# A change to a kernel

A Trainium2 kernel in raw Bass for eight cores. Each change is traced through the code before it is run; then its result is given, and at the end why.

## The inputs

From the reference program:

~~~python
kernel_name = 'mk_seq_preln_d1_jaxref_1024_ed2715'
def setup_inputs(seed: int = 0):
    np.random.seed(seed)
    _w = jnp.asarray
    def _L0_attn_setup():
        import jax, jax.numpy as jnp
        import numpy as np
        B, S, E, H = (2, 2048, 1024, 16)
        D = E // H
        key = jax.random.key(seed)
        ks = jax.random.split(key, 8)
        hidden_states = jax.random.normal(ks[0], (B, S, E), dtype=jnp.float32)
        Wq = jax.random.normal(ks[1], (E, E), dtype=jnp.float32) * 0.02
        Wk = jax.random.normal(ks[2], (E, E), dtype=jnp.float32) * 0.02
        Wv = jax.random.normal(ks[3], (E, E), dtype=jnp.float32) * 0.02
        bq = jnp.zeros((E,), jnp.float32)
        bk = jnp.zeros((E,), jnp.float32)
        bv = jnp.zeros((E,), jnp.float32)
        eye = jnp.eye(E, dtype=jnp.float32)
        Wfq = eye + jax.random.normal(ks[4], (E, E), dtype=jnp.float32) * 0.02
        Wfk = eye + jax.random.normal(ks[5], (E, E), dtype=jnp.float32) * 0.02
        bfq = jnp.zeros((E,), jnp.float32)
        bfk = jnp.zeros((E,), jnp.float32)
        return dict(hidden_states=hidden_states, Wq=Wq, bq=bq, Wk=Wk, bk=bk, Wv=Wv, bv=bv, Wfq=Wfq, bfq=bfq, Wfk=Wfk, bfk=bfk)
    _L0_attn_in = _L0_attn_setup()
    def _L0_ffn_setup():
        import jax, jax.numpy as jnp
        import numpy as np
        HIDDEN = 1024
        INNER = 4096
        def _weight_quant(w):
            scale = 1.0 / jnp.clip(jnp.mean(jnp.abs(w)), 1e-05)
            wq = jnp.clip(jnp.round(w * scale), -1.0, 1.0) / scale
            return w + jax.lax.stop_gradient(wq - w)
        def _act_quant(x):
            scale = 127.0 / jnp.clip(jnp.max(jnp.abs(x), axis=-1, keepdims=True), 1e-05)
            xq = jnp.clip(jnp.round(x * scale), -128.0, 127.0) / scale
            return x + jax.lax.stop_gradient(xq - x)
        def _bitlinear(x, w):
            return jnp.einsum('bsi,oi->bso', _act_quant(x), _weight_quant(w))
        key = jax.random.key(seed)
        k0, k1, k2, k3 = jax.random.split(key, 4)
        x = jax.random.normal(k0, (4, 2048, HIDDEN), dtype=jnp.float32)
        w_gate = jax.random.normal(k1, (INNER, HIDDEN), dtype=jnp.float32) / np.sqrt(HIDDEN)
        w_up = jax.random.normal(k2, (INNER, HIDDEN), dtype=jnp.float32) / np.sqrt(HIDDEN)
        w_down = jax.random.normal(k3, (HIDDEN, INNER), dtype=jnp.float32) / np.sqrt(INNER)
        return {'x': x, 'w_gate': w_gate, 'w_up': w_up, 'w_down': w_down}
    _L0_ffn_in = _L0_ffn_setup()
    _d = {
        "L0_attn_hidden_states": _L0_attn_in["hidden_states"],
        "L0_attn_Wq": _L0_attn_in["Wq"],
        "L0_attn_bq": _L0_attn_in["bq"],
        "L0_attn_Wk": _L0_attn_in["Wk"],
        "L0_attn_bk": _L0_attn_in["bk"],
        "L0_attn_Wv": _L0_attn_in["Wv"],
        "L0_attn_bv": _L0_attn_in["bv"],
        "L0_attn_Wfq": _L0_attn_in["Wfq"],
        "L0_attn_bfq": _L0_attn_in["bfq"],
        "L0_attn_Wfk": _L0_attn_in["Wfk"],
        "L0_attn_bfk": _L0_attn_in["bfk"],
        "L0_ffn_w_gate": _L0_ffn_in["w_gate"],
        "L0_ffn_w_up": _L0_ffn_in["w_up"],
        "L0_ffn_w_down": _L0_ffn_in["w_down"],
    }
    _x0 = _d["L0_attn_hidden_states"]
    _d["L0_attn_hidden_states"] = jax.random.normal(jax.random.fold_in(jax.random.key(seed), 1), (4, 4096, 1024), dtype=_x0.dtype)
    del _x0
    return _d
~~~

## The kernel

This version passes the check below. Parts that the changes do not touch are left out, as marked.

~~~python
import numpy as np
import ml_dtypes
import concourse.bass as bass
import concourse.mybir as mybir
from concourse.bass_utils import run_bass_kernel_spmd
from contextlib import ExitStack
F32 = mybir.dt.float32
F16 = mybir.dt.float16
BF16 = mybir.dt.bfloat16
I32 = mybir.dt.int32
F8 = mybir.dt.float8e4
AX = mybir.AxisListType.X
ALU = mybir.AluOpType
ACTF = mybir.ActivationFunctionType
bfd = ml_dtypes.bfloat16
D = 1024
CH = D // 128
DI = 4096
NPAIR = 8
PSTR = 130
EPS = 1e-5
TQ = 16
TKV = 32
NQ = TQ * 128
ROUND32 = 12582912.0
ROUND16 = 1536.0
DEFER = 5
NE = 8
NWST = 4
NWF = 3
NP1 = 10
NTAIL = 4
NRET = 3
NPRE = 3
LAG = 3
NXF = 6
class Queue:
    def __init__(self, e, sems):
        self.e, self.sems, self.met, self.held, self.n = e, sems, {}, None, 0
    def wait_ge(self, name, value):
        if value <= self.met.get(name, 0):
            return
        self.met[name] = value
        if self.held:
            self.e.wait_ge(*self.held)
        self.held = (self.sems[name], value)
    def put(self, inst, done=None, by=1):
        if self.held:
            inst.wait_op(self.held[0], self.held[1], "sem-ge")
            self.held = None
        if done:
            inst.then_inc(self.sems[done], by)
        return inst
    def tick(self, inst, own):
        self.put(inst, own)
        self.n += 1
        return self.n
    def after(self, own, n):
        self.wait_ge(own, n)
SEMS = """
ids b8 bfk bfq bv dX0 dX1 dX2 dX3 dF4 dF5
dS0 dS1 dS2 dS3 dS4 dS5 dS6 dS7 dW0 dW1 dW2 dW3
dR013 dR014 dR015 dR113 dR114 dR115 dE0 dE1 dE2 dE3 dE4 dL0 dL1
dH0 dH1 dG00 dG01 dG02 dG10 dG11 dG12 dY0 dY1 dY2 dY3 dY4 dY5
XT V CK BK K KV Q CQ MN ctx AT G U down
dve memset mv XH XTe VRv CKv castv TK MK TQ MQ rz CQe BKe brep msum mean scale
deq kvsv rden cm x2 mv2 xc r2 mxr f2 sgu aqT h hmx hs hc y
act r r2a VRa CKa casta EK VE VC EQ unit kvsa aq16 silu hq
xb usc hr
""".split()
def build_nc():
    nc = bass.Bass("TRN2", target_bir_lowering=False,
                   dynamic_dma_scratch_size=1024)
    def ext(name, shape, dt=F32):
        return nc.dram_tensor(name, shape, dt, kind="ExternalInput")
# ... lines 76 to 82 left out
    y_out = nc.dram_tensor("y", [NQ, D], F32, kind="ExternalOutput")
    s_eq = nc.dram_tensor("s_eq", [TQ * D, 128], BF16, kind="Internal")
    s_hq = nc.dram_tensor("s_hq", [TQ * DI, 128], BF16, kind="Internal")
    top = [1152]
    def region(size):
        top[0] += size
        assert top[0] <= 229344, top[0]
        return top[0] - size
    def sb(name, n, dt, off):
        return nc.alloc_sbuf_tensor_at(name, [128, n], dt, offset=off)
    rSM = region(4352)
    rWG, rWU, rWC = region(32768), region(32768), region(32768)
    rWV, rXR, rLG = region(16384), region(16384), region(8192)
    rXT, rXH, rVS = region(16384), region(6144), region(4160)
    rBB, rKV, rTM = region(8192), region(2112), region(4096)
    rBV, rEL, rWS = region(4096), region(2048), region(8192 * NWST)
    rHQ = region(4096)
    rJK = rSM + 2304
    identb = sb("identb", 128, BF16, rSM)
    identh = sb("identh", 128, F16, rSM + 256)
    ones = sb("ones", 128, F32, rSM + 512)
    b8 = sb("b8", 2 * CH, F32, rSM + 1024)
    cst = sb("cst", 8, F32, rSM + 1088)
    absc = sb("absc", 48, F32, rSM + 1152)
    msum = sb("msum", 16, F32, rSM + 1344)
    bnst = sb("bnst", 4 * 12, F32, rSM + 1408)
    mv = sb("mv", 4 * 2, F32, rSM + 1600)
    rr = sb("rr", 4, F32, rSM + 1632)
    nm = sb("nm", 8, F32, rSM + 1664)
    zk = sb("zk", 2, F32, rSM + 1696)
    rz = sb("rz", 2, F32, rSM + 1728)
    ks = sb("ks", 8, F32, rSM + 1760)
    rden = sb("rden", 16, F32, rSM + 1792)
    bn2 = sb("bn2", 12, F32, rSM + 1856)
    mv2 = sb("mv2", 2, F32, rSM + 1920)
    l2 = sb("l2", 16, F32, rSM + 1952)
    hmx = sb("hmx", 8, F32, rSM + 2016)
    hsc = sb("hsc", 32, F32, rSM + 2176)
    nw = sb("nw", 2, F32, rSM + 2112)
    lnv = sb("lnv", 4, F32, rSM + 2144)
    wnat = sb("wnat", CH * D, BF16, rWG)
    wfT = sb("wfT", CH * D, BF16, rWG + 16384)
    wg8 = sb("wg8", CH * DI, F8, rWG)
    stage = sb("stage", 8 * D, F32, rWU)
# ... lines 127 to 131 left out
    vra = sb("vra", 4 * D, F32, rWC)
    vrb = [sb(f"vrb{k}", D, F32, o) for k, o in enumerate(
        [rLG + 4096, rBV, rTM, rBB + 4096])]
    hmid = sb("hmid", DI, F32, rWV)
    xr = sb("xr", 4 * D, F32, rXR)
    lg = sb("lg", 2 * D, F32, rLG)
    hqs = sb("hqs", DI, BF16, rLG)
    xTs = [sb(f"xT{k}", D, BF16, o) for k, o in enumerate(
        [rXT, rXT + 2048, rXT + 4096, rXT + 6144, rXT + 8192, rXT + 10240,
         rHQ, rHQ + 2048])]
    eqs = [sb(f"eq{k}", D, BF16, o) for k, o in enumerate(
        [rHQ, rXT + 10240, rXT + 12288, rXT + 14336, rHQ + 2048])]
    NEQ = len(eqs)
    brep = sb("brep", 2 * CH * 128, BF16, rXT + 12288)
    silu = sb("silu", 2 * 512, F32, rXT + 8192)
    hqTa = sb("hqTa", DI, BF16, rXT)
    hqTb = sb("hqTb", DI, BF16, rBB)
    hqTc = sb("hqTc", 2 * D, BF16, rXT + 12288)
    hqTd = sb("hqTd", 2 * D, BF16, rHQ)
    xhs = [sb("xh", D, BF16, rXH), sb("xh_odd", D, BF16, rXH + 2048)]
    ek = sb("ek", 2 * D, BF16, rXH + 2048)
    aqT = sb("aqT", 2 * D, BF16, rXH)
    aq16 = sb("aq16", D, F16, rXH + 4096)
    vst = sb("vst", 2 * NPAIR * PSTR, BF16, rVS)
    eld = [sb("eld0", D, BF16, rEL), sb("eld1", D, BF16, rVS)]
    bkc = sb("bkc", D, F32, rBB)
# ... lines 158 to 165 left out
    def hqT_at(t, c):
        if t % 3 < 2:
            b = (hqTa, hqTb)[t % 3]
        else:
            b, c = (hqTc, hqTd)[c // 16], c % 16
        return b, c * 128
    def xf(t, a=0, b=D):
        s = t % NXF
        r = xr if s < 4 else xr2
        s = s % 4
        return r[:, s * D + a:s * D + b]
    def xh_of(i):
        return xhs[i % 2 if i < NE else 0]
    def xT_of(i):
        return xTs[i if i < NE else (i - NE) % 5]
    def vraw(i):
        return vra[:, i * D:(i + 1) * D] if i < 4 else vrb[i - 4][...]
    st = ExitStack()
    ps = st.enter_context(nc.psum_tensor("ps", [128, 4096], F32))
    S = {n: st.enter_context(nc.semaphore(n)) for n in SEMS}
    AB = [ps[:, 0:1024], ps[:, 1024:2048]]
    G = [ps[:, 0:512], ps[:, 512:1024]]
    U = [ps[:, 1024:1536], ps[:, 1536:2048]]
    T = ps[:, 2048:2560]
    Tb, Th = T.bitcast(BF16), T.bitcast(F16)
    KB = [ps[:, 2560:3072], ps[:, 3072:3584], ps[:, 3584:4096]]
    def bank4(i):
        return ps[:, 1024 * i:1024 * i + 512].bitcast(BF16)
    wnat3 = wnat[...].rearrange("p (j d) -> p j d", d=D)
    def rows(name, j, dst):
        return (name, j, w_in[name].ap()[j * 128:(j + 1) * 128, :],
                lambda s: s, dst[:, j * D:(j + 1) * D])
    def block(b, h):
        return ("wk", 2 * b + h,
                w_in["wk"].ap()[h * 512:(h + 1) * 512,
                                b * 256:(b + 1) * 256]
                .rearrange("(j p) c -> p j c", p=128),
                lambda s: s.rearrange("p (j c) -> p j c", c=256),
                wnat3[:, 4 * h:4 * h + 4, b * 256:(b + 1) * 256])
# ... lines 205 to 209 left out
    NC = len(pieces)
    NV = 24
    piece_no = {(c[0], c[1]): n for n, c in enumerate(pieces)}
    EARLY = (NV, NV + 1, NV + 2, NV + 4)
    def slot_of(n):
        return stage[:, (n % 8) * D:(n % 8 + 1) * D]
    def on_dve(n):
        return n >= 8 and (n % 2 == 0 if n < NV else n % 4 != 3)
# ... lines 218 to 221 left out
    def cast_of(name, j):
        return cast_at[piece_no[name, j]]
    WI = [wg_in, wu_in, wd_in]
    def unit_src(w, u):
        if w < 2:
            c, h = u // 2, u % 2
            return WI[w].ap()[c * 128:(c + 1) * 128, h * 2048:(h + 1) * 2048]
        return wd_in.ap()[u * 256:(u + 1) * 256, :].rearrange(
            "(c p) i -> p c i", p=128)
    def unit_dst(w, u):
        return (wg8, wu8, wd8)[w][:, u * 2048:(u + 1) * 2048]
# ... lines 233 to 240 left out
    NA = len(units)
    units += [(1, 2, u) for u in range(NP1, 16)] + [(2, 2, u) for u in range(16)]
    unit_no = {k: n for n, k in enumerate(units)}
    NU = len(units)
# ... lines 245 to 247 left out
    slot_len = [4 + (4 if i >= NE else 0) +
                (4 if i in cq_slot or TQ <= i < TKV - DEFER else 0)
                for i in range(TKV - 2)]
    slot_units = {i: [] for i in range(TKV)}
    for n in range(NPRE, NA):
        want = sum(slot_len[:4]) + (n + 1 - NPRE) * sum(slot_len[4:]) / (
            NA - NPRE)
        slot_units[next(i for i in range(TKV - 2) if sum(
            slot_len[:i + 1]) >= want - 1e-6)].append(n)
    slot_of_unit = {n: i for i, l in slot_units.items() for n in l}
    mean_at = {slot_of_unit[unit_no[1, w, 15]] + 2: w for w in range(2)}
    ffn_units = {}
    n1 = NA
    n1 += NTAIL
    for t, at_oc in enumerate([(1, 2, 5, 6, 7), (2, 3, 4, 5, 6, 7), (2, 3, 4, 5, 6, 7), (2,)]):
        ffn_units[t] = {oc: n1 + k for k, oc in enumerate(at_oc)}
        n1 += len(at_oc)
    assert n1 == NU
    wslot_of, k = [], 0
    for n, (p_, w, u) in enumerate(units):
        if w < 2 and u in kept:
            wslot_of.append(None)
        else:
# ... lines 271 to 287 left out
    def wslot(n):
        s = wslot_of[n]
        if s is None:
            k = units[n][2] - 16 + NRET
            return keep[units[n][1]][:, k * 2048:(k + 1) * 2048]
        return wst[:, s * 2048:(s + 1) * 2048]
    def start_unit(q, n):
        p_, w, u = units[n]
        dst = wslot(n)
        if w == 2:
            dst = dst.rearrange("p (c i) -> p c i", i=D)
        if wslot_of[n] is None:
            if w == 0:
                q.wait_ge("CQ", 9)
            else:
                q.wait_ge(*cast_at[NC - 1])
                q.wait_ge(*cast_at[NC - 2])
        elif prev_in_slot[n] is not None:
            q.wait_ge("unit", prev_in_slot[n] + 1)
        q.put(q.e.dma_start(dst, unit_src(w, u)), loaded[n][0], 16)
# ... lines 308 to 321 left out
    seq.append(("Q", late_q[2]))
    bank_of = {k: n % 2 for n, k in enumerate(seq)}
    bank_of["Q", late_q[3]], bank_of["Q", late_q[4]] = 0, 1
    def raw_done(i):
        return ("VRv", 1) if i == 2 else ("VRa", i + 1 if i < 2 else i)
    def cke_done(m):
        return ("CKv" if m % 2 == 0 else "CKa", m // 2 + 1)
    def x_done(i):
        return f"dX{i % 4}", 16 * (i // 4 + 1)
    def x2in_done(t):
        s = t % NXF
        return ((f"dX{s}", 16 * (8 + t // NXF + 1)) if s < 4 else
                (f"dF{s}", 16 * (t // NXF + 1)))
    def y_done(t):
        return f"dY{t % NXF}", 16 * (t // NXF + 1)
    def eqs_done(t):
        return f"dE{t % NEQ}", 16 * (t // NEQ + 1)
    def eld_done(t):
        return f"dL{t % 2}", 16 * (t // 2 + 1)
    def ctx_bank(t, part):
        return KB[part] if t <= LAG + 1 else (KB[0], T, KB[0])[part]
    lg1 = lg[:, D:2 * D]
    lq_at = {t: lg1 for t in range(TQ - DEFER + 1)}
    lq_at[late_q[1]] = lg[:, 0:D]
    lq_at[late_q[2]] = hmid[:, 2 * D:3 * D]
    lq_at[late_q[3]] = lg1
    lq_at[late_q[4]] = hmid[:, 3 * D:4 * D]
    def xsrc(i):
        t, src = (i, x_oth) if i < TQ else (i - TQ, x_own)
        return src.ap()[t * 128:(t + 1) * 128, :]
    def tensor(e):
# ... lines 353 to 355 left out
        def product(key, lhs, rhs, freed):
            b = bank_of[key]
            pe.wait_ge(*free[b])
            free[b] = freed
            for h in range(2):
                for c in range(CH):
                    pe.put(e.matmul(AB[b][:, 512 * h:512 * h + 512], lhs(c),
                                    rhs[:, c * D + 512 * h:c * D + 512 * h + 512],
                                    start=(c == 0), stop=(c == CH - 1)),
                           key[0] if h == 1 and c == CH - 1 else None)
        def x_lhs(i):
            x = xT_of(i)
            return lambda c: x[:, c * 128:c * 128 + 128]
        def col_lhs(m):
            return lambda c: wnat[:, c * D + m * 128:c * D + m * 128 + 128]
        def brep_lhs(k):
            return lambda c: brep[:, k * D + c * 128:k * D + c * 128 + 128]
        def transposes(i, out):
            pe.wait_ge("XH", i + 1)
            pe.wait_ge("ids", 32)
            for c in range(CH):
                pe.put(e.transpose(out[:, c * 128:(c + 1) * 128],
                                   xh_of(i)[:, c * 128:(c + 1) * 128], identb[...]),
                       "XT" if c == CH - 1 else None)
        def v4(i, j):
            pe.wait_ge("XTe", i + 1)
            pe.wait_ge(*cast_of("wvT", j))
            for h in range(2):
                pe.put(e.matmul(
                    ps[:, 1024 * i + 512 * h:1024 * i + 512 * h + 512],
                    xT_of(i)[:, j * 128:j * 128 + 128],
                    wv[:, j * D + 512 * h:j * D + 512 * h + 512],
                    start=(j == 0), stop=(j == CH - 1)),
                    "V" if h == 1 and j == CH - 1 else None)
        def xt(i):
            pe.wait_ge(*t_free[0])
            transposes(i, Tb)
            t_free[0] = ("XTe", i + 1)
# ... lines 394 to 406 left out
        def k_(i):
            pe.wait_ge("XTe", i + 1)
            pe.wait_ge(*cke_done(7))
            pe.wait_ge(*cke_done(6))
            product(("K", i), x_lhs(i), wck, ("TK", i + 1))
        def v_(i):
            pe.wait_ge("XTe", i + 1)
            product(("V", i), x_lhs(i), wv,
                    raw_done(i) if i < NE else ("VC", i + 1))
        def q_(t):
            pe.wait_ge("CQe", 8)
            product(("Q", t), x_lhs(TQ + t), wcq, ("TQ", t + 1))
        def mean(w):
            pe.wait_ge("msum", order_of_scale[w])
            pe.wait_ge(*t_free[0])
            pe.put(e.matmul(T[:, 0:1], ones[...], msum[:, w:w + 1], start=True,
                            stop=True), "MN")
            t_free[0] = ("mean", order_of_scale[w])
# ... lines 425 to 485 left out
        q_(late_q[1])
        def ctx(t, part, bank):
            prs = range(3 * part, min(3 * part + 3, NPAIR))
            pe.wait_ge("kvsv", 1)
            pe.wait_ge("kvsa", 1)
            pe.wait_ge(*eld_done(t))
            for k, pr in enumerate(prs):
                pe.put(e.matmul(
                    bank[:, PSTR * k:PSTR * k + PSTR],
                    eld[t % 2][:, pr * 128:pr * 128 + 128],
                    kvs[:, pr * PSTR:pr * PSTR + PSTR],
                    start=(k == 0), stop=(pr in (2, 5, 7))),
                    "ctx" if pr in (2, 5, 7) else None)
        def aq_transposes(t):
            pe.wait_ge(*t_free[0])
            pe.wait_ge("aq16", t + 1)
            for c in range(CH):
                pe.put(e.transpose(Th[:, c * 128:(c + 1) * 128],
                                   aq16[:, c * 128:(c + 1) * 128], identh[...]),
                       "AT" if c == CH - 1 else None)
            t_free[0] = ("aqT", t + 1)
        def down(t, h):
            if t:
                pe.wait_ge("y", 2 * (t - 1) + h + 1)
            else:
                pe.wait_ge("cm", 3 * (LAG + 1) + 2 + h)
            for c in range(32):
                b, o = hqT_at(t, c)
                pe.wait_ge(f"dG{c // 16}{t % 3}", 16 * (t // 3 + 1))
                pe.wait_ge("unit", unit_no[2, 2, c // 2] + 1)
                pe.put(e.matmul(
                    KB[1 + h], b[:, o:o + 128],
                    wd8[:, c * D + 512 * h:c * D + 512 * h + 512],
                    start=(c == 0), stop=(c == 31)),
                    "down" if c == 31 else None)
        def half(t, oc, out, w8, done):
            a = aqT[:, (t % 2) * D:(t % 2 + 1) * D]
            for c in range(CH):
                pe.put(e.matmul(
                    out, a[:, c * 128:c * 128 + 128],
                    w8[:, c * DI + 512 * oc:c * DI + 512 * oc + 512],
                    start=(c == 0), stop=(c == CH - 1)),
                    done if c == CH - 1 else None)
        for p in range(3):
            ctx(0, p, KB[p])
        q_(late_q[2])
        q_(late_q[3])
        q_(late_q[4])
        aq_transposes(0)
        for t in range(TQ):
            if 0 < t <= LAG:
                pe.wait_ge("cm", 3 * t + 3)
                for k in range(3):
                    ctx(t + 1, k, KB[k])
            for oc in range(8):
                b = oc % 2
                k = 8 * t + oc
# ... lines 543 to 548 left out
                half(t, oc, G[b], wg8, "G")
                if k < 2:
                    pe.wait_ge("TQ", late_q[4] + 1)
                else:
                    pe.wait_ge("h", k - 1)
                half(t, oc, U[b], wu8, "U")
                if t == 0 and oc == 4:
                    mean(2)
                if oc == 0 and (t == 0 or LAG < t < TQ - 1):
                    pe.wait_ge("cm", 3 * t + 3)
                    ctx(t + 1, 0, KB[0])
                    if t == 0:
                        ctx(t + 1, 1, KB[1])
                        ctx(t + 1, 2, KB[2])
                    else:
                        pe.wait_ge(*t_free[0])
                        ctx(t + 1, 1, T)
                        t_free[0] = ("cm", 3 * (t + 1) + 2)
                if LAG < t < TQ - 1 and oc == 1:
                    pe.wait_ge("cm", 3 * (t + 1) + 1)
                    ctx(t + 1, 2, KB[0])
                if t + 1 < TQ and oc == 6:
                    aq_transposes(t + 1)
            if t >= LAG:
                down(t - LAG, 0)
                down(t - LAG, 1)
        for t in range(TQ - LAG, TQ):
            down(t, 0)
            down(t, 1)
    def sync(e):
        sp = Queue(e, S)
        def load(sem, out, in_):
            sp.put(e.dma_start(out, in_), sem, 16)
        def load_x(i):
            if i >= 4:
                sp.wait_ge("XH", i - 3)
            load(x_done(i)[0], xr[:, (i % 4) * D:(i % 4 + 1) * D], xsrc(i))
        def load_bias(n, dst):
            load(n, dst[...], b_in[n].ap().rearrange("(a d) -> a d", a=1)
                 .broadcast_to([128, D]))
        def load_piece(n):
            if n >= 8:
                sp.wait_ge(*cast_at[n - 8])
            load(f"dS{n % 8}", pieces[n][3](slot_of(n)), pieces[n][2])
        load_x(0)
# ... lines 594 to 611 left out
        for n in range(4):
            start_unit(sp, n)
        for n in range(NV, NV + 8):
            load_piece(n)
        start_unit(sp, 4)
        def load_xf(t):
            if t < 4:
                sp.wait_ge("XH", TKV - 3 + t)
            elif t < NXF:
                sp.wait_ge("unit", last_x + 1)
            else:
                sp.wait_ge(*y_done(t - NXF))
            load(x2in_done(t)[0], xf(t), xsrc(TQ + t))
        for i in range(TKV):
            if i < 2:
                for n in range(NV + 8 + 4 * i, NV + 12 + 4 * i):
                    load_piece(n)
            if i == NE:
                sp.wait_ge("VE", 8)
                load_bias("bfq", bqc)
                load_bias("bv", bvb)
            if 4 <= i < TKV - 4:
                load_x(i + 4)
            elif i >= TKV - 4:
# ... lines 636 to 639 left out
        def load_eld(t):
            if t >= 2:
                sp.wait_ge("ctx", 3 * (t - 2) + 3)
            elif t == 1:
                sp.wait_ge("KV", TKV)
            sp.wait_ge(*eqs_done(t))
            sp.put(e.dma_start(eld[t % 2][...],
                               s_eq.ap()[t * D:(t + 1) * D, :], transpose=True),
                   eld_done(t)[0], 16)
        def store_y(t):
            sp.wait_ge("y", 2 * t + 2)
            sp.put(e.dma_start(y_out.ap()[t * 128:(t + 1) * 128, :], xf(t)),
                   y_done(t)[0], 16)
        def hq_rows(t, h):
            o = t * DI + 2048 * h
            return s_hq.ap()[o:o + 2048, :]
        def hq_out(t):
            for h in range(2):
                sp.wait_ge("hq", 4 * t + 2 * h + 2)
                sp.put(e.dma_start(
                    hq_rows(t, h).rearrange("(c n) k -> n c k", n=128),
                    hqs[:, 2048 * h:2048 * h + 2048].rearrange(
                        "p (c k) -> p c k", k=128)), f"dH{h}", 16)
        def hq_back(t):
            for h in range(2):
                if t >= 3:
                    sp.wait_ge("down", 2 * (t - 3) + 2)
                sp.wait_ge("Q", TQ)
                sp.wait_ge("EQ", TQ - 1)
                for k in range(NEQ):
                    sp.wait_ge(*eqs_done(TQ - 1 - k))
                sp.wait_ge(f"dH{h}", 16 * (t + 1))
                b, o = hqT_at(t, 16 * h)
                sp.put(e.dma_start(b[:, o:o + 2048], hq_rows(t, h),
                                   transpose=True), f"dG{h}{t % 3}", 16)
        load_eld(0)
        for n in range(NA, NA + NWF):
            start_unit(sp, n)
        load_eld(1)
        load_xf(4)
        load_xf(5)
        for t in range(TQ):
            if t + 2 < TQ:
                load_eld(t + 2)
            if t:
                hq_out(t - 1)
            if t == 3:
                hq_back(0)
            if t == 4:
                hq_back(1)
            if t >= 4:
                hq_back(t - 2)
            if t > LAG:
                store_y(t - 1 - LAG)
            if NXF <= t + 2 < TQ:
                load_xf(t + 2)
        hq_back(TQ - 2)
        hq_out(TQ - 1)
        hq_back(TQ - 1)
        for t in range(TQ - 1 - LAG, TQ):
            store_y(t)
        for t in range(TQ - NXF, TQ):
            sp.wait_ge(*y_done(t))
        sp.put(e.nop())
    def vector(e):
        v = Queue(e, S)
        def cast(n):
            name, j, _, view, out = pieces[n]
            v.wait_ge(f"dS{n % 8}", 16 * (n // 8 + 1))
            if n >= NV:
                v.wait_ge("BK", 1)
            v.put(e.tensor_copy(out, view(slot_of(n))), "castv")
# ... lines 712 to 731 left out
        def xt_out(i):
            v.wait_ge("XT", i + 1)
            v.put(e.tensor_copy(xT_of(i)[...], bank4(i) if i < 4 else Tb), "XTe")
# ... lines 735 to 744 left out
        def tq(t):
            v.wait_ge("Q", t + 1)
            v.wait_ge("CQe", 9)
            if 0 < t <= TQ - DEFER:
                v.wait_ge("EQ", t)
            elif t == late_q[1]:
                v.wait_ge("EK", TKV)
            elif t == late_q[3]:
                v.wait_ge("EQ", late_q[0] + 1)
            v.put(e.tensor_tensor(lq_at[t], AB[bank_of["Q", t]], bqc[...],
                                  op=ALU.add), "TQ")
        def mq(t):
            v.wait_ge("TQ", t + 1)
            if t >= 6:
                v.wait_ge("EQ", t - 5)
            v.put(e.reduce_max(nm[:, 2 + t % 6:3 + t % 6], lq_at[t], axis=AX,
                               negate=True), "MQ")
        def cke(m):
            v.wait_ge("CK", m + 1)
            v.put(e.tensor_copy(wck[:, m * D:(m + 1) * D],
                                AB[bank_of["CK", m]]), "CKv")
        def cqe(m):
            b = AB[bank_of["CQ", m]]
            v.wait_ge("CQ", m + 1)
            if m < 8:
                v.wait_ge("VE", m // 2 + 1)
                v.put(e.tensor_copy(wcq[:, m * D:(m + 1) * D], b), "CQe")
            else:
                v.wait_ge("bfq", 16)
                v.put(e.tensor_tensor(bqc[...], bqc[...], b, op=ALU.add), "CQe")
        def mean1(w):
            v.wait_ge("unit", unit_no[1, w, 15] + 1)
            v.put(e.reduce_sum(msum[:, w:w + 1], absc[:, 16 * w:16 * w + 16],
                               axis=AX), "msum")
        def mean2(w):
            v.wait_ge("MN", order_of_scale[w])
            v.put(e.tensor_scalar(
                msum[:, 12 + w:13 + w], T[:, 0:1], 1.0 / (D * DI), EPS,
                op0=ALU.mult, op1=ALU.max), "mean")
            v.wait_ge("mean", order_of_scale[w])
            v.put(e.reciprocal(msum[:, 4 + w:5 + w], msum[:, 12 + w:13 + w]),
                  "scale")
            v.put(e.tensor_scalar(
                msum[:, 8 + w:9 + w], msum[:, 12 + w:13 + w],
                1.0 / 127.0 if w < 2 else 1.0, None, op0=ALU.mult), "deq")
# ... lines 790 to 866 left out
        tq(late_q[0])
        v.wait_ge("KV", TKV)
        pv = KB[0][:, 0:3 * PSTR].rearrange("p (c k) -> p c k", k=PSTR)
        kv = kvs[:, 0:3 * PSTR].rearrange("p (c k) -> p c k", k=PSTR)
# ... lines 871 to 878 left out
        tq(late_q[1])
        def ctx(t, part, bank):
            npr = 3 if part < 2 else 2
            r = rden[:, 6 * part:6 * part + 2 * npr]
            pv = bank[:, 0:npr * PSTR].rearrange("p (c k) -> p c k", k=PSTR)
            o = tmp[:, 384 * part:384 * part + npr * 128]
            x2 = xf(t, 384 * part, 384 * part + npr * 128)
            n = 3 * t + part + 1
            v.wait_ge("ctx", n)
            v.put(e.reciprocal(r.rearrange("p (c k) -> p c k", k=2),
                               pv[:, :, 128:130]), "rden")
            v.wait_ge("rden", n)
            v.put(e.tensor_tensor(
                o.rearrange("p (c h k) -> p c h k", h=2, k=64),
                pv[:, :, 0:128].rearrange("p c (h k) -> p c h k", k=64),
                r.rearrange("p (c h k) -> p c h k", h=2, k=1)
                .broadcast_to([128, npr, 2, 64]), op=ALU.mult), "cm")
            v.wait_ge("cm", n)
            v.wait_ge("xb", t + 1)
            v.put(e.tensor_tensor(x2, x2, o, op=ALU.add), "x2")
        def ln2a(t):
            x2 = xf(t)
            v.wait_ge("x2", 3 * t + 3)
            for h in range(2):
                k = v.tick(e.bn_stats(bn2[:, 6 * h:6 * h + 6],
                                      x2[:, 512 * h:512 * h + 512]), "dve")
            v.after("dve", k)
            v.put(e.bn_aggr(mv2[...], bn2[...]), "mv2")
            v.wait_ge("mv2", t + 1)
            if t:
                v.wait_ge("aq16", t)
            v.put(e.tensor_scalar(tmp[...], x2, mv2[:, 0:1], None,
                                  op0=ALU.subtract), "xc")
# ... lines 912 to 962 left out
        def aqt(t):
            s = t % 2
            v.wait_ge("AT", t + 1)
            v.put(e.tensor_scalar(aqT[:, s * D:(s + 1) * D], Th, -ROUND16, None,
                                  op0=ALU.add), "aqT")
# ... lines 968 to 975 left out
        aqt(0)
        tq(late_q[4])
        mq(late_q[3])
        mq(late_q[4])
        def y_(t, h):
            x2 = xf(t, 512 * h, 512 * h + 512)
            d = 8 * (t % 4)
            if h == 0:
                v.wait_ge("hc", t + 1)
                v.wait_ge("deq", 3)
                k = v.tick(e.tensor_scalar(
                    hsc[:, d + 3:d + 4], hsc[:, d + 1:d + 2], msum[:, 10:11],
                    None, op0=ALU.mult), "dve")
                v.after("dve", k)
            v.wait_ge("down", 2 * t + h + 1)
            v.put(e.scalar_tensor_tensor(
                x2, KB[1 + h], hsc[:, d + 3:d + 4], x2, op0=ALU.mult,
                op1=ALU.add), "y")
        def h_(t, oc):
            s, s2, k = 8 * (t % 2), 4 * (t % 2), oc // 2
            n = 8 * t + oc + 1
            v.wait_ge("U", n)
            v.wait_ge("silu", n)
            v.wait_ge("sgu", 2 * t + 2)
            if t:
                v.wait_ge("hq", 4 * (t - 1) + k + 1)
            elif k > 1:
                v.wait_ge("EQ", late_q[2 * k - 2] + 1)
            v.put(e.scalar_tensor_tensor(
                hmid[:, 512 * oc:512 * oc + 512], U[oc % 2], l2[:, s + 6:s + 7],
                silu[:, (oc % 2) * 512:(oc % 2) * 512 + 512],
                op0=ALU.mult, op1=ALU.mult), "h")
            if oc % 2:
                v.wait_ge("h", n)
                v.put(e.tensor_reduce(
                    hmx[:, s2 + k:s2 + k + 1], hmid[:, D * k:D * k + D],
                    axis=AX, op=ALU.max, apply_absolute_value=True), "hmx")
        def h_scale(t):
            s, s2 = 8 * (t % 4), 4 * (t % 2)
            v.wait_ge("hmx", 4 * t + 4)
            k = v.tick(e.tensor_reduce(hsc[:, s:s + 1], hmx[:, s2:s2 + 4],
                                       axis=AX, op=ALU.max), "dve")
            v.after("dve", k)
            v.put(e.tensor_scalar(hsc[:, s + 1:s + 2], hsc[:, s:s + 1], EPS,
                                  1.0 / 127.0, op0=ALU.max, op1=ALU.mult), "hc")
            v.wait_ge("hc", t + 1)
            v.put(e.reciprocal(hsc[:, s + 2:s + 3], hsc[:, s + 1:s + 2]), "hs")
        for t in range(TQ):
            if 0 < t <= LAG:
                for k in range(3):
                    ctx(t + 1, k, ctx_bank(t + 1, k))
            for oc in range(8):
                h_(t, oc)
                if t == 0 and oc == 4 - 1:
                    mean1(2)
                if t == 0 and oc == 4:
                    mean2(2)
                if t + 1 < TQ:
                    if oc == 0 and not 0 < t <= LAG:
                        ctx(t + 1, 0, ctx_bank(t + 1, 0))
                        ctx(t + 1, 1, ctx_bank(t + 1, 1))
                    if oc == 1 and not 0 < t <= LAG:
                        ctx(t + 1, 2, ctx_bank(t + 1, 2))
                    if oc == 2:
                        ln2a(t + 1)
                    if oc == 3:
                        ln2b(t + 1)
                    if oc == 4:
                        ln2c(t + 1)
                    if oc == 6:
                        aqt(t + 1)
            h_scale(t)
            if t >= LAG:
                y_(t - LAG, 0)
                y_(t - LAG, 1)
        for t in range(TQ - LAG, TQ):
            y_(t, 0)
            y_(t, 1)
    def scalar(e):
        a = Queue(e, S)
        last_junk = [0]
        def rstd(i):
            s = i % 4
            a.wait_ge("memset", 4)
            a.wait_ge("mv", i + 1)
            k = a.tick(e.activation(lnv[:, s:s + 1], mv[:, 2 * s + 1:2 * s + 2],
                                    ACTF.Ln, bias=cst[:, 0:1], scale=1.0), "act")
            a.after("act", k)
            a.put(e.activation(rr[:, s:s + 1], lnv[:, s:s + 1], ACTF.Exp,
                               bias=0.0, scale=-0.5), "r")
        def cast(n):
            name, j, _, view, out = pieces[n]
            a.wait_ge(f"dS{n % 8}", 16 * (n // 8 + 1))
            if n >= NV:
                a.wait_ge("BK", 1)
            a.put(e.activation(out, view(slot_of(n)), ACTF.Copy, bias=0.0,
                               scale=1.0), "casta")
        def v_raw(i):
            b = (ps[:, 1024 * i:1024 * i + 1024] if i < 4 else
                 AB[bank_of["V", i]])
            a.wait_ge("V", i + 1)
            a.put(e.activation(vraw(i), b, ACTF.Copy, bias=0.0, scale=1.0),
                  "VRa")
        def cke(m):
            a.wait_ge("CK", m + 1)
            a.put(e.activation(wck[:, m * D:(m + 1) * D], AB[bank_of["CK", m]],
                               ACTF.Copy, bias=0.0, scale=1.0), "CKa")
        def unit(n):
            p_, w, u = units[n]
            b = wslot(n)
            if p_ == 1:
                k = 16 * w + u
                a.wait_ge(*loaded[n])
                if wslot_of[n] is None and last_junk[0]:
                    a.wait_ge("unit", last_junk[0])
                a.put(e.activation(
                    junk[...] if wslot_of[n] is None else b, b, ACTF.Abs,
                    bias=0.0, scale=1.0, accum_out=absc[:, k:k + 1],
                    saturate=False), "unit")
                if wslot_of[n] is None:
                    last_junk[0] = n + 1
                return
            a.wait_ge("usc", scaled[n])
            if w == 0 and u == 16 - NRET:
                a.wait_ge("CQ", 9)
            if w == 1 and u == 16 - NRET:
                a.wait_ge(*cast_at[NC - 1])
                a.wait_ge(*cast_at[NC - 2])
            if w == 2 and u == 0:
                a.wait_ge("Q", TQ)
            a.put(e.activation(unit_dst(w, u), b, ACTF.Sign, bias=cst[:, 1:2],
                               scale=1.0, saturate=False), "unit")
# ... lines 1108 to 1140 left out
        def ek_(i):
            a.wait_ge("MK", i + 1)
            if i >= 2:
                a.wait_ge("KV", i - 1)
            a.put(e.activation(
                ek[:, (i % 2) * D:(i % 2 + 1) * D], lg[:, 0:D], ACTF.Exp,
                bias=nm[:, i % 2:i % 2 + 1], scale=1.0,
                accum_out=zk[:, i % 2:i % 2 + 1]), "EK")
        def ve(i):
# ... lines 1150 to 1163 left out
            a.put(e.activation(
                o[:, :, 128:129],
                rz[:, s:s + 1].rearrange("p (c k) -> p c k", c=1)
                .broadcast_to([128, NPAIR, 1]), ACTF.Copy, bias=0.0,
                scale=1.0), "VC")
        def eq_(t):
            k = t % NEQ
            if t >= NEQ:
                a.wait_ge(*eqs_done(t - NEQ))
            else:
                a.wait_ge("CQ", 9)
            a.wait_ge("MQ", t + 1)
            a.put(e.activation(
                eqs[k][...], lq_at[t], ACTF.Exp,
                bias=nm[:, 2 + t % 6:3 + t % 6], scale=1.0), "EQ")
            a.wait_ge("EQ", t + 1)
            a.put(e.dma_start(
                s_eq.ap()[t * D:(t + 1) * D, :].rearrange(
                    "(c n) k -> n c k", n=128),
                eqs[k][...].rearrange("p (c k) -> p c k", k=128)), f"dE{k}", 16)
        def tail_unit(k):
            unit(NA + k)
            start_unit(a, NA + k + NWF)
        ek_(0)
        ek_(1)
        for i in range(TKV):
            us = slot_units[i]
            ve(i)
# ... lines 1192 to 1211 left out
        tail_unit(0)
        a.wait_ge("KV", TKV)
        a.wait_ge("memset", 4)
        for b in (1, 2):
# ... lines 1216 to 1237 left out
        def aq(t):
            s = 8 * (t % 2)
            a.wait_ge("f2", t + 1)
            if t:
                a.wait_ge("AT", t)
            a.put(e.activation(aq16[...], tmp[...], ACTF.Copy, bias=ROUND16,
                               scale=l2[:, s + 4:s + 5]), "aq16")
# ... lines 1245 to 1248 left out
        def silu_(t, oc):
            s, n = 8 * (t % 2), 8 * t + oc + 1
            a.wait_ge("sgu", 2 * t + 1)
            if n > 2:
                a.wait_ge("h", n - 2)
            elif n == 2:
                a.wait_ge(*eqs_done(late_q[0]))
            else:
                a.wait_ge("Q", late_q[2] + 1)
            a.wait_ge("G", n)
            a.put(e.activation(
                silu[:, (oc % 2) * 512:(oc % 2) * 512 + 512], G[oc % 2],
                ACTF.Silu, bias=0.0, scale=l2[:, s + 5:s + 6]), "silu")
        def hq_(t, g):
            if t:
                a.wait_ge(f"dH{g // 2}", 16 * t)
            else:
                a.wait_ge("EQ", TQ - 1)
            a.wait_ge("hr", 4 * t + g + 1)
            a.put(e.activation(
                hqs[:, g * D:(g + 1) * D], hmid[:, g * D:(g + 1) * D],
                ACTF.Copy, bias=-ROUND32, scale=1.0), "hq")
        for t in range(TQ):
            us = ffn_units.get(t, {})
            for oc in range(8):
                if 0 < t <= LAG and oc < 2:
                    hq_(t - 1, 2 * oc)
                    silu_(t, oc)
                    hq_(t - 1, 2 * oc + 1)
                else:
                    silu_(t, oc)
                if t + 1 < TQ and oc == 5:
                    aq(t + 1)
                if oc in us:
                    unit(us[oc])
                    if us[oc] + NWF < NU:
                        start_unit(a, us[oc] + NWF)
            if t >= LAG:
                for g in range(4):
                    hq_(t, g)
    def gpsimd(e):
        g = Queue(e, S)
        def unit(n):
            p_, w, u = units[n]
            if p_ == 1:
                return
            b = wslot(n)
            if wslot_of[n] is None:
                g.wait_ge("unit", unit_no[1, w, u] + 1)
            else:
                g.wait_ge(*loaded[n])
            g.wait_ge("scale", order_of_scale[w])
            g.put(e.tensor_scalar(b, b, msum[:, 4 + w:5 + w], ROUND32,
                                  op0=ALU.mult, op1=ALU.add), "usc")
        def x_bias(t):
            g.wait_ge("bv", 16)
            g.wait_ge(*x2in_done(t))
            g.put(e.tensor_tensor(xf(t), xf(t), bvb[...], op=ALU.add), "xb")
        def h_round(t, k):
            o = hmid[:, k * D:(k + 1) * D]
            s = 8 * (t % 4) + 2
            g.wait_ge("hs", t + 1)
            g.put(e.tensor_scalar(o, o, hsc[:, s:s + 1], ROUND32, op0=ALU.mult,
                                  op1=ALU.add), "hr")
        for i in range(TKV):
            for n in slot_units[i]:
                unit(n)
        x_bias(0)
        x_bias(1)
        for t in range(TQ):
            if t:
                for k in range(4):
                    h_round(t - 1, k)
            if t + 2 < TQ:
                x_bias(t + 2)
            for n in ffn_units.get(t, {}).values():
                unit(n)
        for k in range(4):
            h_round(TQ - 1, k)
# ... lines 1328 to 1335 left out
def _layouts(inputs):
    def f32(n):
        return np.asarray(inputs[n], np.float32)
    hs = f32("L0_attn_hidden_states")
    B, S, _ = hs.shape
# ... lines 1341 to 1366 left out
def kernel(**inputs):
    nc = build_nc()
    res = run_bass_kernel_spmd(nc, _layouts(inputs), core_ids=list(range(8)))
    B, S, E = inputs["L0_attn_hidden_states"].shape
    out = np.empty((B, S, E), np.float32)
    half = S // 2
    for c in range(2 * B):
        b, h = c // 2, c % 2
        out[b, h * half:(h + 1) * half] = res.results[c]["y"]
    return out
~~~

## The check

Each version is built for the chip and then run in the instruction-level simulator with its race detector on. The run must end, and the outputs must be finite and agree with the reference within bounds. A version can fail by a data race, a semaphore race, a deadlock, NaN or inf, wrong values, a read of memory that it has not written, or a refusal by the build. The simulator fills memory that was never written with NaN and refuses most reads of bytes that still belong to an earlier tile.

## Change 1, to the kernel above

~~~diff
--- before.py
+++ after.py
@@ -28,11 +28,12 @@
 NE = 8
 NWST = 4
 NWF = 3
-NP1 = 10
+NP1 = 0
 NTAIL = 4
 NRET = 3
 NPRE = 3
 LAG = 3
+FD = 4
 NXF = 6
 class Queue:
     def __init__(self, e, sems):
@@ -61,7 +62,7 @@
 ids b8 bfk bfq bv dX0 dX1 dX2 dX3 dF4 dF5
 dS0 dS1 dS2 dS3 dS4 dS5 dS6 dS7 dW0 dW1 dW2 dW3
 dR013 dR014 dR015 dR113 dR114 dR115 dE0 dE1 dE2 dE3 dE4 dL0 dL1
-dH0 dH1 dG00 dG01 dG02 dG10 dG11 dG12 dY0 dY1 dY2 dY3 dY4 dY5
+dH0 dH1 dG00 dG01 dG02 dG10 dG11 dG12 dY0 dY1 dY2 dY3 dY4 dY5 dXone dYone
 XT V CK BK K KV Q CQ MN ctx AT G U down
 dve memset mv XH XTe VRv CKv castv TK MK TQ MQ rz CQe BKe brep msum mean scale
 deq kvsv rden cm x2 mv2 xc r2 mxr f2 sgu aqT h hmx hs hc y
@@ -90,7 +91,7 @@
         return top[0] - size
     def sb(name, n, dt, off):
         return nc.alloc_sbuf_tensor_at(name, [128, n], dt, offset=off)
-    rSM = region(4352)
+    rSM = region(4608)
     rWG, rWU, rWC = region(32768), region(32768), region(32768)
     rWV, rXR, rLG = region(16384), region(16384), region(8192)
     rXT, rXH, rVS = region(16384), region(6144), region(4160)
@@ -117,7 +118,7 @@
     mv2 = sb("mv2", 2, F32, rSM + 1920)
     l2 = sb("l2", 16, F32, rSM + 1952)
     hmx = sb("hmx", 8, F32, rSM + 2016)
-    hsc = sb("hsc", 32, F32, rSM + 2176)
+    hsc = sb("hsc", 64, F32, rSM + 4352)
     nw = sb("nw", 2, F32, rSM + 2112)
     lnv = sb("lnv", 4, F32, rSM + 2144)
     wnat = sb("wnat", CH * D, BF16, rWG)
@@ -142,12 +143,15 @@
     eqs = [sb(f"eq{k}", D, BF16, o) for k, o in enumerate(
         [rHQ, rXT + 10240, rXT + 12288, rXT + 14336, rHQ + 2048])]
     NEQ = len(eqs)
+    def eq_buf(t):
+        return xT_of(TQ + t) if t > TQ - DEFER else eqs[t % NEQ]
     brep = sb("brep", 2 * CH * 128, BF16, rXT + 12288)
     silu = sb("silu", 2 * 512, F32, rXT + 8192)
     hqTa = sb("hqTa", DI, BF16, rXT)
     hqTb = sb("hqTb", DI, BF16, rBB)
     hqTc = sb("hqTc", 2 * D, BF16, rXT + 12288)
     hqTd = sb("hqTd", 2 * D, BF16, rHQ)
+    xone = sb("xone", D, F32, rXT + 12288)
     xhs = [sb("xh", D, BF16, rXH), sb("xh_odd", D, BF16, rXH + 2048)]
     ek = sb("ek", 2 * D, BF16, rXH + 2048)
     aqT = sb("aqT", 2 * D, BF16, rXH)
@@ -169,8 +173,12 @@
         else:
             b, c = (hqTc, hqTd)[c // 16], c % 16
         return b, c * 128
+    def turn(t):
+        return t - 1 if t > 1 else 0
     def xf(t, a=0, b=D):
-        s = t % NXF
+        if t == 1:
+            return xone[:, a:b]
+        s = turn(t) % NXF
         r = xr if s < 4 else xr2
         s = s % 4
         return r[:, s * D + a:s * D + b]
@@ -259,7 +267,7 @@
     ffn_units = {}
     n1 = NA
     n1 += NTAIL
-    for t, at_oc in enumerate([(1, 2, 5, 6, 7), (2, 3, 4, 5, 6, 7), (2, 3, 4, 5, 6, 7), (2,)]):
+    for t, at_oc in enumerate([(1, 2, 3, 5, 6, 7), (2, 3, 4, 5, 6, 7), (2, 3, 4, 5, 6, 7), (2, 3, 4, 5, 6, 7), (2, 3, 4, 5)]):
         ffn_units[t] = {oc: n1 + k for k, oc in enumerate(at_oc)}
         n1 += len(at_oc)
     assert n1 == NU
@@ -329,17 +337,23 @@
     def x_done(i):
         return f"dX{i % 4}", 16 * (i // 4 + 1)
     def x2in_done(t):
-        s = t % NXF
-        return ((f"dX{s}", 16 * (8 + t // NXF + 1)) if s < 4 else
-                (f"dF{s}", 16 * (t // NXF + 1)))
+        if t == 1:
+            return "dXone", 16
+        s, k = turn(t) % NXF, turn(t) // NXF
+        return ((f"dX{s}", 16 * (8 + k + 1)) if s < 4 else
+                (f"dF{s}", 16 * (k + 1)))
     def y_done(t):
-        return f"dY{t % NXF}", 16 * (t // NXF + 1)
+        if t == 1:
+            return "dYone", 16
+        return f"dY{turn(t) % NXF}", 16 * (turn(t) // NXF + 1)
     def eqs_done(t):
         return f"dE{t % NEQ}", 16 * (t // NEQ + 1)
     def eld_done(t):
         return f"dL{t % 2}", 16 * (t // 2 + 1)
     def ctx_bank(t, part):
-        return KB[part] if t <= LAG + 1 else (KB[0], T, KB[0])[part]
+        return KB[part] if t <= FD + 1 else (KB[0], T, KB[0])[part]
+    def downs(t):
+        return () if t < FD else range(FD - LAG + 1) if t == FD else (t - LAG,)
     lg1 = lg[:, D:2 * D]
     lq_at = {t: lg1 for t in range(TQ - DEFER + 1)}
     lq_at[late_q[1]] = lg[:, 0:D]
@@ -508,7 +522,7 @@
             if t:
                 pe.wait_ge("y", 2 * (t - 1) + h + 1)
             else:
-                pe.wait_ge("cm", 3 * (LAG + 1) + 2 + h)
+                pe.wait_ge("cm", 3 * (FD + 1) + 2 + h)
             for c in range(32):
                 b, o = hqT_at(t, c)
                 pe.wait_ge(f"dG{c // 16}{t % 3}", 16 * (t // 3 + 1))
@@ -533,7 +547,7 @@
         q_(late_q[4])
         aq_transposes(0)
         for t in range(TQ):
-            if 0 < t <= LAG:
+            if 0 < t <= FD:
                 pe.wait_ge("cm", 3 * t + 3)
                 for k in range(3):
                     ctx(t + 1, k, KB[k])
@@ -552,9 +566,9 @@
                 else:
                     pe.wait_ge("h", k - 1)
                 half(t, oc, U[b], wu8, "U")
-                if t == 0 and oc == 4:
+                if t == 2 and oc == 1:
                     mean(2)
-                if oc == 0 and (t == 0 or LAG < t < TQ - 1):
+                if oc == 0 and (t == 0 or FD < t < TQ - 1):
                     pe.wait_ge("cm", 3 * t + 3)
                     ctx(t + 1, 0, KB[0])
                     if t == 0:
@@ -564,14 +578,14 @@
                         pe.wait_ge(*t_free[0])
                         ctx(t + 1, 1, T)
                         t_free[0] = ("cm", 3 * (t + 1) + 2)
-                if LAG < t < TQ - 1 and oc == 1:
+                if FD < t < TQ - 1 and oc == 1:
                     pe.wait_ge("cm", 3 * (t + 1) + 1)
                     ctx(t + 1, 2, KB[0])
                 if t + 1 < TQ and oc == 6:
                     aq_transposes(t + 1)
-            if t >= LAG:
-                down(t - LAG, 0)
-                down(t - LAG, 1)
+            for d in downs(t):
+                down(d, 0)
+                down(d, 1)
         for t in range(TQ - LAG, TQ):
             down(t, 0)
             down(t, 1)
@@ -615,12 +629,16 @@
             load_piece(n)
         start_unit(sp, 4)
         def load_xf(t):
-            if t < 4:
-                sp.wait_ge("XH", TKV - 3 + t)
-            elif t < NXF:
+            k = turn(t)
+            if t == 1:
+                sp.wait_ge(*eqs_done(2 * NEQ - 3))
+                sp.wait_ge(*eqs_done(2 * NEQ - 2))
+            elif k < 4:
+                sp.wait_ge("XH", TKV - 3 + k)
+            elif k < NXF:
                 sp.wait_ge("unit", last_x + 1)
             else:
-                sp.wait_ge(*y_done(t - NXF))
+                sp.wait_ge(*y_done(t - NXF if t > NXF + 1 else 0))
             load(x2in_done(t)[0], xf(t), xsrc(TQ + t))
         for i in range(TKV):
             if i < 2:
@@ -664,6 +682,8 @@
             for h in range(2):
                 if t >= 3:
                     sp.wait_ge("down", 2 * (t - 3) + 2)
+                if t == 2 and h == 0:
+                    sp.wait_ge(*y_done(1))
                 sp.wait_ge("Q", TQ)
                 sp.wait_ge("EQ", TQ - 1)
                 for k in range(NEQ):
@@ -683,16 +703,17 @@
                 load_eld(t + 2)
             if t:
                 hq_out(t - 1)
-            if t == 3:
+            if t == FD:
                 hq_back(0)
-            if t == 4:
                 hq_back(1)
-            if t >= 4:
-                hq_back(t - 2)
-            if t > LAG:
-                store_y(t - 1 - LAG)
+            for d in downs(t - 1):
+                store_y(d)
             if NXF <= t + 2 < TQ:
                 load_xf(t + 2)
+            if t == FD + 1:
+                hq_back(2)
+            if t > FD:
+                hq_back(t - 2)
         hq_back(TQ - 2)
         hq_out(TQ - 1)
         hq_back(TQ - 1)
@@ -979,7 +1000,7 @@
         mq(late_q[4])
         def y_(t, h):
             x2 = xf(t, 512 * h, 512 * h + 512)
-            d = 8 * (t % 4)
+            d = 8 * (t % 8)
             if h == 0:
                 v.wait_ge("hc", t + 1)
                 v.wait_ge("deq", 3)
@@ -1011,7 +1032,7 @@
                     hmx[:, s2 + k:s2 + k + 1], hmid[:, D * k:D * k + D],
                     axis=AX, op=ALU.max, apply_absolute_value=True), "hmx")
         def h_scale(t):
-            s, s2 = 8 * (t % 4), 4 * (t % 2)
+            s, s2 = 8 * (t % 8), 4 * (t % 2)
             v.wait_ge("hmx", 4 * t + 4)
             k = v.tick(e.tensor_reduce(hsc[:, s:s + 1], hmx[:, s2:s2 + 4],
                                        axis=AX, op=ALU.max), "dve")
@@ -1021,20 +1042,20 @@
             v.wait_ge("hc", t + 1)
             v.put(e.reciprocal(hsc[:, s + 2:s + 3], hsc[:, s + 1:s + 2]), "hs")
         for t in range(TQ):
-            if 0 < t <= LAG:
+            if 0 < t <= FD:
                 for k in range(3):
                     ctx(t + 1, k, ctx_bank(t + 1, k))
             for oc in range(8):
                 h_(t, oc)
-                if t == 0 and oc == 4 - 1:
+                if t == 2 and oc == 1 - 1:
                     mean1(2)
-                if t == 0 and oc == 4:
+                if t == 2 and oc == 1:
                     mean2(2)
                 if t + 1 < TQ:
-                    if oc == 0 and not 0 < t <= LAG:
+                    if oc == 0 and not 0 < t <= FD:
                         ctx(t + 1, 0, ctx_bank(t + 1, 0))
                         ctx(t + 1, 1, ctx_bank(t + 1, 1))
-                    if oc == 1 and not 0 < t <= LAG:
+                    if oc == 1 and not 0 < t <= FD:
                         ctx(t + 1, 2, ctx_bank(t + 1, 2))
                     if oc == 2:
                         ln2a(t + 1)
@@ -1045,9 +1066,9 @@
                     if oc == 6:
                         aqt(t + 1)
             h_scale(t)
-            if t >= LAG:
-                y_(t - LAG, 0)
-                y_(t - LAG, 1)
+            for d in downs(t):
+                y_(d, 0)
+                y_(d, 1)
         for t in range(TQ - LAG, TQ):
             y_(t, 0)
             y_(t, 1)
@@ -1174,13 +1195,13 @@
                 a.wait_ge("CQ", 9)
             a.wait_ge("MQ", t + 1)
             a.put(e.activation(
-                eqs[k][...], lq_at[t], ACTF.Exp,
+                eq_buf(t)[...], lq_at[t], ACTF.Exp,
                 bias=nm[:, 2 + t % 6:3 + t % 6], scale=1.0), "EQ")
             a.wait_ge("EQ", t + 1)
             a.put(e.dma_start(
                 s_eq.ap()[t * D:(t + 1) * D, :].rearrange(
                     "(c n) k -> n c k", n=128),
-                eqs[k][...].rearrange("p (c k) -> p c k", k=128)), f"dE{k}", 16)
+                eq_buf(t)[...].rearrange("p (c k) -> p c k", k=128)), f"dE{k}", 16)
         def tail_unit(k):
             unit(NA + k)
             start_unit(a, NA + k + NWF)
@@ -1271,7 +1292,7 @@
         for t in range(TQ):
             us = ffn_units.get(t, {})
             for oc in range(8):
-                if 0 < t <= LAG and oc < 2:
+                if 0 < t <= FD and oc < 2:
                     hq_(t - 1, 2 * oc)
                     silu_(t, oc)
                     hq_(t - 1, 2 * oc + 1)
@@ -1283,7 +1304,7 @@
                     unit(us[oc])
                     if us[oc] + NWF < NU:
                         start_unit(a, us[oc] + NWF)
-            if t >= LAG:
+            if t >= FD:
                 for g in range(4):
                     hq_(t, g)
     def gpsimd(e):
@@ -1306,7 +1327,7 @@
             g.put(e.tensor_tensor(xf(t), xf(t), bvb[...], op=ALU.add), "xb")
         def h_round(t, k):
             o = hmid[:, k * D:(k + 1) * D]
-            s = 8 * (t % 4) + 2
+            s = 8 * (t % 8) + 2
             g.wait_ge("hs", t + 1)
             g.put(e.tensor_scalar(o, o, hsc[:, s:s + 1], ROUND32, op0=ALU.mult,
                                   op1=ALU.add), "hr")
~~~

### Trace

1. Hunks in order.
- `NP1` goes 10→0 and `FD = 4` is new. Semaphores `dXone` and `dYone` are new.
- `rSM` grows by 256 B. `hsc` becomes 64 F32 at `rSM + 4352`.
- `eq_buf` puts Q tiles 12..15 into `xT_of(TQ + t)`. `xone` sits at `rXT + 12288`. `turn` renumbers `xf`, `x2in_done` and `y_done`.
- `ffn_units` is relisted. `ctx_bank` and `downs` use `FD`, and the first `down` wait becomes `3 * (FD + 1) + 2 + h`.
- `mean(2)`, `mean1(2)` and `mean2(2)` move to t=2.
- `load_xf` has new waits, and `hq_back` has a `y_done(1)` wait. The sync loop is reordered.
- The `hsc` ring is `t % 8`. The loop bounds in tensor, vector and scalar use `FD`.

2. Space. 1152+4608=5760; +98304=104064; +40960=145024; +26688=171712; +14400=186112; +38912=225024; +4096=229120, against 229344. It fits. `hsc` takes bytes 4352..4608 of `rSM`, exactly the added 256, past the end of the old region. Its largest index is 8*7+3=59.

3. Unit count. After `NA` come 16 phase-1 and 16 phase-2 `wd` units, 32 in all. `NTAIL` 4 + 6+6+6+6+4 = 32, so `assert n1 == NU` holds. Tail: NA..NA+3; t=0: NA+4..9; t=1: NA+10..15; t=2 begins at NA+16, which is (2,2,0); t=4 ends at NA+31. The order of the units before `NA` is in lines left out. The printed `slot_units` formula with fewer units only spreads them wider.

4. Is the third mean ready before its users? The last Abs unit, NA+15, runs on ACT at t=1 oc=7. `mean1(2)` on DVE follows `h_(2,0)` and waits for that unit. PE `mean(2)` follows U(2,1) and waits `msum`. `mean2(2)` follows `h_(2,1)`. ACT takes unit NA+16 only after `silu_(2,2)`, which needs h(2,0), and GpSimd's `wait_ge("scale", ...)` depends on work already issued. No cycle. Bank T: `mean` waits `t_free`, which is aqT 3, and then sets ("mean", order), which `aq_transposes(3)` waits for. `deq` 3 is first needed at t=4.

5. Do `xone` and the Q tiles collide? `xone` covers `eqs[2]` and `eqs[3]`. Their tiles are 2, 7 and 3, 8; tiles 12 and 13 now go elsewhere. `eqs_done(2 * NEQ - 3)` is tile 7 (dE2 ≥ 32) and the next is tile 8 (dE3 ≥ 32). So the store DMAs have read both buffers before the load. The skill's DMA page counts only the full increment as landed, and 32 is two full ones; tile 12 increments `dE2` only after `eqs_done(7)`. `brep` there is older still, behind the `CQ` 9 wait of the first eqs.

6. Do the new Exp destinations overwrite live x tiles? Tiles 12..15 map to (28-8)%5=0, then 1, 2, 3. Readers of `xTs[0]` are K, V and Q of tile 28. `eq_(12)` waits MQ 13, which follows TQ 13, which follows Q(12). `q_(late_q[1])` is issued after the main loop. By the skill's TensorE page matmuls complete in program order, so earlier K and V readers are done too. Nothing writes `xT` after tile 31. The next writer is `hqTa` (bytes 0..8192 of `rXT`): `hq_back` waits `eqs_done` for tiles 15..11, covering all four stores. `silu` at 8192..12288 meets only xT4 and `eqs[1]` (tile 11), still guarded by `Q` and `eqs_done(late_q[0])`.

7. Slot numbering. Tile 0 is slot 0; tile 2 slot 1; 3 slot 2; 4 slot 3; 5 slot 4; 6 slot 5; 7 slot 0 again. XH waits are `TKV - 3 + k`: tile 2 waits 30, tile 4 waits 32, the release of that `xr` quarter. Tiles 5 and 6 wait `last_x`. `x2in_done`: tile 2 dX1 144, tile 4 dX3 144, tile 6 dF5 16, tile 7 dX0 160; the 32 x loads leave 128 each, so counts agree. Tile 7 waits `y_done(0)`; tile 8 (slot 1, formerly tile 2) waits `y_done(2)`; tile 15 (turn 14, slot 2) waits tile 9, turn 8. Right. Final waits on tiles 10..15 cover turns 9..14, all six dY semaphores.

8. Does `load_xf(1)` stall sync into a cycle? The exact loop lines are partly left out. `load_x` has issued every x tile by i=27, and `xf` loads come at i ≥ 28. Q tiles are issued from slot 16 up to slot 26, so tile 8's Exp does not need those later sync instructions as far as printed lines show.

9. Down schedule. `downs`: t<4 none; t=4 gives 0, 1; t=5 gives 2; t=15 gives 12; tail 13..15. All covered once, and tensor and vector agree. Sync t=4: `load_eld(6)`, `hq_out(3)`, `hq_back(0)`, `hq_back(1)`, `load_xf(6)`. `hq_out(3)` needs hq 16, issued by ACT at t=4 oc 0 and 1, from GpSimd `h_round(3)`. PE's down(0) then has `dG` and the last unit (ACT t=4 oc=5). That unit's GpSimd half sits behind `x_bias(6)`, whose load follows `hq_back(1)`, none waiting for a down. Closed.

10. Sync t=5: `store_y(0)` and `store_y(1)` precede `load_xf(7)`, then `hq_back(2)` waits `y_done(1)`, so its store is already issued. `hqTc` over `xone` is ordered by dYone. `hq_back(3)` waits down 2, done at PE t=4. At t=6 `store_y(2)` needs down(2), whose `hq_back(2)` was issued at t=5.

11. PSUM. ctx(5) still uses KB[1] and KB[2]; down(0,h) waits cm 17 and 18, exactly its parts 1 and 2. ctx(6) goes to KB[0], T, KB[0] on both PE and DVE, with `FD < t` guards matching.

12. `hsc`. h_scale(4) runs before y_(0). With `t % 8` it writes entries 32.. while y_(0) reads entry 1; the producer, `h_round` and `y_` all use `t % 8`. `hq_` covers 0..3 at t=1..4 and 4..15 at their own t, in order. h(4,·) waits hq counts issued before or beside its silu.

13. Forecast: nothing found fails. The riskiest access is `xone` over `eqs[2]`, `eqs[3]` and `hqTc`. It is closed by the two `eqs_done` waits in `load_xf` and `sp.wait_ge(*y_done(1))` in `hq_back`. The remaining doubt is the unit order in unseen lines with `NP1 = 0`. The version is expected to pass.

Verdict before the run: it passes the check (chance of passing: 84 in 100).

### Result

The version passed the check. It also gave the right result on a Trainium2 chip.

## Why change 1 passed

A near version failed with a data race:

~~~text
RaceCondition: Single-core race (core 0)
WRITE(xone_102) without proper synchronization with prior op READ(eq3_94) that updates dE3 to 32, but this WRITE only waited on dE3 >= 16. Both are SDMA packets (numbered per (queue, engine) ring, over the whole run, in the order their producers registered them): prior is packets on HWDGE queue of Activation (qActDynamicHW) engines 0,1,2,3,4,5,6,7,8,9,10,11,12,13,14,15 (#14 on engine 0); current is packets on HWDGE queue of SP (qSPDynamicHW) engines 0,1,2,3,4,5,6,7,8,9,10,11,12,13,14,15 (#130 on engine 0): different DMA queues, and nothing but a waited semaphore orders packets across queues. R [cut]
[cut]
~~~

From that version to this one:

~~~diff
--- before.py
+++ after.py
@@ -633,4 +633,5 @@
             if t == 1:
                 sp.wait_ge(*eqs_done(2 * NEQ - 3))
+                sp.wait_ge(*eqs_done(2 * NEQ - 2))
             elif k < 4:
                 sp.wait_ge("XH", TKV - 3 + k)
~~~

The place where the near version breaks is the load into `xone`. `xone` is 4096 bytes at `rXT + 12288`, so it covers both `eqs[2]` (`rXT + 12288`) and `eqs[3]` (`rXT + 14336`), 2048 bytes each. Their last tiles are 7 and 8, because `eq_buf` sends tiles 12 to 15 elsewhere. Each buffer's last reader is a store DMA queued by ACT, while `xone` is written by a DMA queued by SP.

With `NEQ` 5, `eqs_done(2 * NEQ - 3)` is tile 7, `dE2` at 32, and `eqs_done(2 * NEQ - 2)` is tile 8, `dE3` at 32. The load waits for both.

The near version lacks only the second wait. Its message names that pair: the read of `eq3_94` that takes `dE3` to 32, against the write of `xone_102`, which had only `dE3 >= 16`. That count belongs to tile 3; tile 8's store could still be reading. The route by which 16 was known is not printed.

The deciding rule is in the message and the skill's DMA page alike: nothing orders DMAs across queues except a waited completion semaphore. At the other end, `sp.wait_ge(*y_done(1))` holds `hqTc` off `xone` until tile 1 is stored; its removal is not run.

The trace in hindsight. Step 5 decided it: it names tiles 7 and 8 and both counts of 32, and the near version's message confirms the tile 8 wait is needed.

Step 6 has one false statement: "`silu` at 8192..12288 meets only xT4 and `eqs[1]`". `xTs[5]` also sits at `rXT + 10240`, for x tile 5; that use is long before `silu`, so the conclusion stands.

Steps 3, 8 and 13 lean on left-out lines: the unit order before `NA`, and the sync slots that issue the first `load_xf` calls. The pass and the chip result settle both doubts for this version.

To carry over. When a new buffer is laid over several ring slots, find the last DMA reader of each slot and check that the loading queue waits on that reader's own semaphore at the count which that reader completes (32 for tile 8 here, although tile 13 later takes `dE3` to 48), one wait per slot.
